# A change to a kernel

A Trainium2 kernel in raw Bass. Each change is traced through the code before it is run; then its result is given, and at the end why.

## The inputs

From the reference program:

~~~python
kernel_name = 'mk_seq_preln_d1_jaxref_r8_e315f4'
~~~

The reference program's inputs, by name, type and shape:

~~~text
L0_attn_x: float32 [1, 2048, 128]
L0_attn_W_in: float32 [576, 128]
L0_attn_dw_weight: float32 [256, 4]
L0_attn_dw_bias: float32 [256]
L0_attn_W_bc: float32 [4096, 256]
L0_attn_W_out: float32 [128, 256]
L0_attn_skip: float32 [256]
L0_attn_A_log: float32 [32, 32]
L0_attn_dt_bias: float32 [32]
L0_ffn_W1: float32 [512, 128]
L0_ffn_b1: float32 [512]
L0_ffn_W2: float32 [128, 512]
L0_ffn_b2: float32 [128]
L0_ffn_scale: float32 []
~~~

## The kernel

This version passes the check below. Parts that the changes do not touch are left out, as marked.

~~~python
from contextlib import ExitStack
import numpy as np
# ... lines 3 to 8 stand in the diff
T = 2048
DM = 128
DI = 256
NH = 32
NS = 32
DH = DI // NH
KC = 4
FF = 512
L = 32
TB = 256
NB = T // TB
CH = TB // L
G = NH // 4
GC = G * CH
HG = GC // 2
TT = T // P
NQ = 4
# ... lines 26 to 28 left out
DT_MIN, DT_MAX, K_MAX = 1e-4, 0.1, 0.5
FG = 4
# ... lines 31 to 38 stand in the diff
        w_bc = sb("w_bc", [P, 2, NQ * NH * NS])
        w_out = sb("w_out", [P, 2, DM])
        conv_w = sb("conv_w", [P, 2, KC])
# ... lines 42 to 49 stand in the diff
        one = sb("one", [P, 1])
        a_exp = sb("a_exp", [P, NS])
        ln_stats = sb("ln_stats", [P, TT, 6])
        ln_mv = sb("ln_mv", [P, TT, 2])
        ln_rstd = sb("ln_rstd", [P, TT])
        xnT = sb("xnT", [P, T])
        x1 = xnT[:, :].rearrange("p (i d) -> p i d", d=DM)
# ... lines 57 to 63 stand in the diff
        alpha = sb("alpha", [P, GC, L])
        rec_t = sb("rec_t", [P, 2, 2, HG])
        Z = sb("Z", [P, 2, GC, L + 1])
        S = sb("S", [P, 2, GC, L + 1])
        E = sb("E", [P, 2, GC, L])
        C = sb("C", [P, 2, GC, L])
        psi_end = sb("psi_end", [P, 2, 2, G, CH])
# ... lines 71 to 89 stand in the diff
        wv = w_bc[:, :, :].rearrange("p a b -> p (a b)")
        w1 = wv[:, 0:FF]
# ... lines 92 to 100 left out
        ps = ctx.enter_context(nc.psum_tensor("ps", [P, 8, 512], F32))
        psf = ps[:, :, :].rearrange("p b c -> p (b c)")
        def slot(gh):
            return psf[:, 1024 * gh:1024 * gh + 1024]
        def slot3(gh):
            return slot(gh).rearrange("p (a l) -> p a l", l=L)
# ... lines 107 to 110 left out
        pro = sem("pro")
        pro_act = sem("pro_act")
        pro_pe = sem("pro_pe")
        x4_stored = sem("x4_stored")
        x4_ready = sem("x4_ready")
        coef_mm = sem("coef_mm")
        d_out = sem("d_out")
# ... lines 118 to 121 left out
        coef_used = sem("coef_used")
        rec_m = sem("rec_m")
        rec_a = sem("rec_a")
        val_mm = sem("val_mm")
        vr_ready = sem("vr_ready")
        gate_ready = sem("gate_ready")
# ... lines 128 to 132 left out
        sq_ready = sem("sq_ready")
        raw_ready = sem("raw_ready")
# ... lines 135 to 143 stand in the diff
        ub_ready = sem("ub_ready")
        begun = sem("begun")
        clearing = sem("clearing")
# ... lines 147 to 152 stand in the diff
        vb_ready = sem("vb_ready")
        y_mm = sem("y_mm")
        yg_step = sem("yg_step")
        out_mm = sem("out_mm")
        x1_ready = sem("x1_ready")
# ... lines 158 to 163 left out
        h_ready = sem("h_ready")
        o_mm = sem("o_mm")
# ... lines 166 to 179 stand in the diff
        @block.sync
        def _(sp):
            sp.dma_start(xin, a["x"].rearrange("(i p) d -> p i d", p=P)).then_inc(x_loaded, 16)
            for dst, src in loads:
# ... lines 184 to 188 left out
            for half in range(2):
                sp.dma_start(w_bc[:, half, :], a["w_bc"][half]).then_inc(w_loaded, 16)
            xtiles = a["x"].rearrange("(b i p) d -> b p i d", i=2, p=P)
            x4_dram = a["x4"]
            sp.wait_ge(pro_act, PRO_ACT)
# ... lines 194 to 209 stand in the diff
            sp.dma_start(b2b, a["b2"].partition_broadcast(P)).then_inc(ffn_w, 16)
            sp.dma_start(b1, a["b1"]).then_inc(ffn_w, 16)
            sp.dma_start(scale, a["scale"].partition_broadcast(P)).then_inc(ffn_w, 16)
            sp.wait_ge(fv, FV_XN)
            sp.dma_start(lt[0:1, :].rearrange("o (t d) -> o t d", d=DM), xn2[1:17, 0, :]).then_inc(lt_moved, 16)
            yd = a["y"].rearrange("(i p) d -> p i d", p=P)
            for f in range(FG):
                sp.wait_ge(o_step, 2 * (f + 1))
                sp.dma_start(yd[:, 4 * f:4 * f + 4, :], yout[:, 4 * f:4 * f + 4, :]).then_inc(stored, 16)
# ... lines 219 to 241 stand in the diff
                        mm = pe.matmul(ps[:, 6 + k, TB * half:TB * half + TB], w_in[:, col:col + P],
                                       xnT[:, bass.ts(b, TB)], start=True, stop=True)
                    mm.then_inc(val_mm, 1)
            def bc_products(b):
                def sums(k):
                    q, gh = k // 2, k % 2
                    pe.wait_ge(sq_ready, 8 * b + k + 1)
                    for g4 in range(4):
                        g = 4 * gh + g4
                        mm = pe.matmul(ps[32 * q:32 * q + 32, 4, 0:TB], band[:, 28 - 4 * g:60 - 4 * g],
# ... lines 252 to 259 stand in the diff
                    if k >= 2:
                        pe.wait_ge(raw_ready, 8 * b + k - 1)
                    for g4 in range(4):
                        col = (q * G + 4 * gh + g4) * P
                        for half in range(2):
                            mm = pe.matmul(slot(gh)[:, TB * g4:TB * g4 + TB], w_bc[:, half, col:col + P],
                                           V[:, half, :], start=(half == 0), stop=(half == 1))
                    mm.then_inc(w_mm, 1)
                    if k >= 1:
# ... lines 269 to 323 stand in the diff
                        gc = g * CH + c
                        out = ps[32 * (g % 4):32 * (g % 4) + 32, 4, (g // 4) * TB + c * L:(g // 4) * TB + c * L + L]
                        pe.matmul(out, ub[:, gc, :], GM[:, gc, :], start=True, stop=False)
                        pe.matmul(out, vb[:, c % 2, 0, g, :], C[:, 0, gc, :], start=False, stop=False)
                        mm = pe.matmul(out, vb[:, c % 2, 1, g, :], C[:, 1, gc, :], start=False, stop=True)
                    mm.then_inc(y_mm, 1)
                pe.wait_ge(yg_step, 3 * b + 3)
                for i in range(2):
                    for half in range(2):
                        mm = pe.matmul(ps[:, 5, DM * i:DM * i + DM], YG[:, half, P * i:P * i + P], w_out[:, half, :],
# ... lines 334 to 339 left out
            for i in range(TT):
                pe.wait_ge(pro_act, 1 + i // 4 + 1)
                mm = pe.matmul(psf[:, 2048 + 64 * i:2048 + 64 * i + 64], xnT[:, P * i:P * i + P],
                               w_in[:, 2 * DI:], start=True, stop=True)
            mm.then_inc(pro_pe, 1)
            pe.wait_ge(pro, PRO_PAR)
            for i in range(TT):
# ... lines 347 to 366 stand in the diff
                pe.transpose(psf[:, DM * i:DM * i + DM], xn2[:, i, :], ident[:, :]).then_inc(fp, 1)
            pe.wait_ge(lt_moved, 16)
            pe.wait_ge(x1_ready, NB + 1)
# ... lines 370 to 373 left out
            for q in range(4):
                for r in range(4):
                    mm = pe.matmul(ps[:, 5, DM * q + 32 * r:DM * q + 32 * r + 32], token(10 + 2 * r),
# ... lines 377 to 387 left out
            def back(f):
                pe.wait_ge(h_ready, 4 * f + 4)
                if f >= 2:
                    pe.wait_ge(o_step, 2 * f - 3)
                for i in range(4):
                    for hb in range(4):
                        mm = pe.matmul(ps[:, 4 + f % 2, DM * i:DM * i + DM], hT[:, f % 2, hb, P * i:P * i + P],
                                       w2[:, hb, :], start=(hb == 0), stop=(hb == 3))
                mm.then_inc(o_mm, 1)
            hidden(0)
            for f in range(FG):
                if f + 1 < FG:
                    hidden(f + 1)
# ... lines 401 to 412 stand in the diff
                act.activation(pi[:, :, 1:], bt[:, :, 1:], ACT.Exp, scale=-1.0).then_inc(pi_ready, 1)
            def front(b):
# ... lines 415 to 423 left out
                for half in range(2):
                    act.activation(V[:, half, :], YG[:, half, :], ACT.Silu,
                                   bias=conv_b[:, half:half + 1]).then_inc(v_ready, 1)
                for k in range(8):
                    q, gh = k // 2, k % 2
# ... lines 429 to 459 stand in the diff
            for k in range(4):
                act.wait_ge(pro_pe, 4 * k + 4)
                act.activation(xnT[:, 512 * k:512 * k + 512], ps[:, k, :], ACT.Copy).then_inc(pro_act, 1)
            act.wait_ge(w_loaded, 16 * NLOAD)
# ... lines 464 to 481 stand in the diff
                act.wait_ge(fp, 4 * k + 4)
                act.activation(xn2T[:, 512 * k:512 * k + 512], ps[:, k, :], ACT.Copy).then_inc(fa, 1)
            for k in range(4 * FG):
# ... lines 485 to 488 left out
                act.activation(hT[:, f % 2, hb, :], ps[:, 6 + k % 2, :], ACT.Gelu,
# ... lines 490 to 517 stand in the diff
            pool.memset(S[:, 0, :, 0:1], 0.0).then_inc(zeroed, 1)
            pool.memset(S[:, 1, :, 0:1], 1.0).then_inc(zeroed, 1)
# ... lines 520 to 555 stand in the diff
                        for gh in range(2):
                            r = slice(HG * gh, HG * gh + HG)
                            if n:
                                dve.wait_ge(rec_a, REC * b + n - 2 + gh + 1)
                            m = coefs[:, r].unsqueeze(1).broadcast_to([P, 2, HG])
                            dve.tensor_tensor(rec_t[:, gh], m, src[:, :, r], ALU.mult).then_inc(rec_m, 1)
                        for gh in range(2):
                            r = slice(HG * gh, HG * gh + HG)
                            dve.wait_ge(rec_m, REC * b + n + gh + 1)
                            dve.tensor_tensor(dst[:, :, r, k + 1], dst[:, :, r, k], rec_t[:, gh],
                                              ALU.add if i else ALU.subtract).then_inc(rec_a, 1)
            def convolution(b):
# ... lines 568 to 571 left out
                for k in range(1, KC):
                    for half in range(2):
                        dve.wait_ge(conv_step, 8 * b + 2 * (k - 1) + half + 1)
                        dve.scalar_tensor_tensor(out=YG[:, half, :], in0=VR[:, half, k:k + TB],
                                                 scalar=conv_w[:, half, k:k + 1], in1=YG[:, half, :],
                                                 op0=ALU.mult, op1=ALU.add).then_inc(conv_step, 1)
                dve.wait_ge(conv_step, 8 * b + 8)
                dve.tensor_copy(VR[:, :, 0:KC - 1], VR[:, :, TB:]).then_inc(tail_ready, 1)
                dve.wait_ge(v_ready, 2 * b + 2)
                dve.transpose(VT[:, :].rearrange("p a b c -> p (a b c)"),
# ... lines 582 to 633 stand in the diff
                    dve.scalar_tensor_tensor(out=YG[:, half, :], in0=V[:, half, :], scalar=skip[:, half:half + 1],
                                             in1=ps[:, 4, TB * half:TB * half + TB], op0=ALU.mult,
                                             op1=ALU.add).then_inc(yg_step, 1)
                dve.wait_ge(yg_step, 3 * b + 2)
                dve.tensor_tensor(YG[:, :, :], YG[:, :, :], GS[:, :, :], ALU.mult).then_inc(yg_step, 1)
# ... lines 639 to 643 left out
            def link(ins):
                count[0] += 1
                ins.then_inc(pro, 1)
                dve.wait_ge(pro, count[0])
# ... lines 648 to 686 left out
            link(dve.tensor_copy(dt_again, dt))
            link(dve.tensor_tensor(dt2, dt, dt, ALU.mult))
            link(dve.tensor_scalar(w, w, 1.0, None, ALU.add))
# ... lines 690 to 730 stand in the diff
            dve.wait_ge(fv, 4)
            for i in range(TT):
                dve.tensor_scalar(xn2[:, i, :], x1[:, i, :], ln_mv[:, i, 0:1], ln_rstd[:, i:i + 1],
                                  ALU.subtract, ALU.mult).then_inc(fv, 1)
# ... lines 735 to 740 left out
            dve.tensor_tensor(x1, x1, b2b.unsqueeze(1).broadcast_to([P, TT, DM]), ALU.add).then_inc(fv, 1)
            dve.wait_ge(fv, FV_XN + 3)
            for f in range(FG):
                dve.wait_ge(o_mm, f + 1)
# ... lines 745 to 751 stand in the diff
    import numpy as _np
# ... lines 753 to 760 left out
    rows = _np.arange(P)
    cols = _np.arange(NH * NS)
    arrays = {
        "x": f["L0_attn_x"].reshape(T, DM), "w_in": win, "w_bc": wbc,
# ... lines 765 to 770 stand in the diff
        "band": (_np.arange(60)[None, :] == 28 + rows[:, None] // NS).astype(_np.float32),
        "ident": _np.eye(P, dtype=_np.float32),
        "causal": (rows[:, None] % L <= _np.arange(L)[None, :]).astype(_np.float32),
    }
    nc = _bacc.Bacc("TRN2", target_bir_lowering=False, num_devices=1)
    args, feed = {}, {}
    for name, shape in _SHAPES.items():
        arr = _np.ascontiguousarray(arrays[name])
        assert arr.shape == shape, (name, arr.shape, shape)
# ... lines 780 to 785 stand in the diff
    return r.results[0]["out_y"].reshape(1, T, DM)
~~~

## The check

Each version is built for the chip and then run in the instruction-level simulator with its race detector on. The run must end, and the outputs must be finite and agree with the reference within bounds. A version can fail by a data race, a semaphore race, a deadlock, NaN or inf, wrong values, a read of memory that it has not written, or a refusal by the build. The simulator fills memory that was never written with NaN and refuses most reads of bytes that still belong to an earlier tile.

## Change 1, to the kernel above

~~~diff
--- before.py
+++ after.py
@@ -3,6 +3,7 @@
 import concourse.bass as bass
 from concourse import mybir
 F32 = mybir.dt.float32
+BF16 = mybir.dt.bfloat16
 ALU = mybir.AluOpType
 ACT = mybir.ActivationFunctionType
 P = 128
@@ -31,8 +32,8 @@
 FT = T // FG
 def mixer_kernel(nc, a):
     with ExitStack() as ctx:
-        def sb(name, shape):
-            return ctx.enter_context(nc.sbuf_tensor(name, shape, F32))
+        def sb(name, shape, dt=F32):
+            return ctx.enter_context(nc.sbuf_tensor(name, shape, dt))
         def sem(name):
             return ctx.enter_context(nc.semaphore(name))
         w_in = sb("w_in", [P, 2 * DI + 2 * NH])
@@ -42,8 +43,9 @@
         conv_b = sb("conv_b", [P, 2])
         skip = sb("skip", [P, 2])
         dt_bias = sb("dt_bias", [P, NH])
-        sel = sb("sel", [P, NH * NS])
+        sel3 = sb("sel3", [3 * NH, NH * NS], BF16)
         coef = sb("coef", [P, NH * NS])
+        a_ch = sb("a_ch", [P, G])
         band = sb("band", [P, 60])
         ident = sb("ident", [P, P])
         causal = sb("causal", [P, L])
@@ -57,7 +59,12 @@
         x4 = sb("x4", [P, TB])
         xt = sb("xt", [P, 2, DM])
         raw = sb("raw", [P, NQ, GC, L])
+        x4b = sb("x4b", [3 * NH, TB], BF16)
         rt = sb("rt", [P, TB])
+        rt_hi = sb("rt_hi", [P, TB], BF16)
+        rt_mid = sb("rt_mid", [P, TB], BF16)
+        rt_lo = sb("rt_lo", [P, TB], BF16)
+        rt3 = sb("rt3", [3 * NH, NQ, TB], BF16)
         pd = sb("pd", [P, GC, L + 1])
         pi = sb("pi", [P, GC, L + 1])
         bt = sb("bt", [P, GC, L + 1])
@@ -71,19 +78,26 @@
         VR = sb("VR", [P, 2, TB + KC - 1])
         V = sb("V", [P, 2, TB])
         GS = sb("GS", [P, 2, TB])
-        VT = sb("VT", [P, 2, CH, L])
         YG = sb("YG", [P, 2, TB])
-        kin = sb("kin", [P, GC, 2, DH])
-        st = sb("st", [P, 2, 2, G, DH])
+        carry = sb("carry", [P, 2, G, DH])
         st_t = sb("st_t", [P, 2, G, DH])
         st_z = sb("st_z", [P, 2, G, DH])
         st_s = sb("st_s", [P, 2, G, DH])
         vb = sb("vb", [P, 2, 2, G, 4 * DH])
+        VT = YG[:, :, :].rearrange("p a (c l) -> p a c l", l=L)
+        raw_flat = raw[:, :].rearrange("p q a l -> p q (a l)")
+        kraw = [raw_flat[:, 0, 1024 * gh:1024 * gh + 512].rearrange("p (a m) -> p a m", m=4 * DH) for gh in range(2)]
+        kin = raw_flat[:, 2, 0:1024].rearrange("p (c k g d) -> p c k g d", c=CH, k=2, g=G)
+        hist = raw_flat[:, 3, 0:1024].rearrange("p (c k g d) -> p c k g d", c=CH, k=2, g=G)
+        st = [carry] + [hist[:, c] for c in range(1, CH)] + [carry]
         GM = raw[:, 0]
         ub = raw[:, 1]
         ET = raw[:, 2:4]
         sq = C[:, 0].rearrange("p a b -> p (a b)").rearrange("p (k c) -> p k c", k=2)
         xT4 = raw[:, 0].rearrange("p a b -> p (a b)")
+        xres = raw[:, 2].rearrange("p a b -> p (a b)")
+        xsplit = [raw[:, 1].rearrange("p a b -> p (a b)").bitcast(BF16)[:, T * k:T * k + T] for k in range(2)]
+        xsplit.append(raw[:, 3].rearrange("p a b -> p (a b)").bitcast(BF16)[:, 0:T])
         xin = E[:, 0].rearrange("p a b -> p (a b)").rearrange("p (i d) -> p i d", d=DM)
         par = C[:, :].rearrange("p a b c -> p (a b c)")[:, 0:TT * 4 * NH].rearrange("p (i k h) -> p i k h", k=4, h=NH)
         tmpf = C[:, :].rearrange("p a b c -> p (a b c)")[:, 2048:4096].rearrange("p (k i h) -> p k i h", k=4, h=NH)
@@ -135,9 +149,11 @@
         nrm_mm = sem("nrm_mm")
         root = sem("root")
         rt_step = sem("rt_step")
+        rt3_ready = sem("rt3_ready")
         r_mm = sem("r_mm")
         normed = sem("normed")
         ec = sem("ec")
+        ec_pool = sem("ec_pool")
         et_ready = sem("et_ready")
         psi_ready = sem("psi_ready")
         ub_zero = sem("ub_zero")
@@ -147,6 +163,7 @@
         g_mm = sem("g_mm")
         gm_ready = sem("gm_ready")
         k_mm = sem("k_mm")
+        kraw_ready = sem("kraw_ready")
         kin_ready = sem("kin_ready")
         st_step = sem("st_step")
         st_ready = sem("st_ready")
@@ -166,14 +183,16 @@
         o_step = sem("o_step")
         stored = sem("stored")
         REC = 2 * 2 * L
-        EC = 13
+        EC = 22
+        RT = 7
         PRO_XN = 2 * TT + 2 + 1
         PRO_EXP = 2 * TT + 2 + TT + 3
-        PRO_PAR = PRO_EXP + 22
-        PRO_ACT = 1 + 4 + 2 + 4
+        PRO_PAR = PRO_EXP + 21
+        PRO_SPLIT = PRO_PAR + 4
+        PRO_ACT = 1 + 4 + 3 + 4
         FV_XN = 4 + TT
         block = ctx.enter_context(nc.Block())
-        loads = [(w_in, a["w_in"]), (sel, a["sel"]), (band, a["band"]), (ident, a["ident"]),
+        loads = [(w_in, a["w_in"]), (coef, a["sel"]), (a_ch, a["A_ch"]), (band, a["band"]), (ident, a["ident"]),
                  (causal, a["causal"]), (conv_w, a["conv_w"]), (conv_b, a["conv_b"]), (skip, a["skip"]),
                  (w_out, a["w_out"])]
         NLOAD = len(loads) + 7
@@ -194,16 +213,31 @@
             sp.dma_start(x4_dram, xT4).then_inc(x4_stored, 16)
             sp.wait_ge(x4_stored, 16)
             x4_blocks = x4_dram.rearrange("p (b t) -> b p t", t=TB)
+            for k in range(3):
+                if k == 0:
+                    sp.wait_ge(pro, PRO_SPLIT)
+                sp.dma_start(a["x4b"][NH * k:NH * k + NH, :], xsplit[k][0:NH, :]).then_inc(x4_stored, 16)
+            sp.wait_ge(x4_stored, 64)
+            x4b_blocks = a["x4b"].rearrange("p (b t) -> b p t", t=TB)
             def block_rows(b):
                 sp.dma_start(x4[:, :], x4_blocks[b]).then_inc(x4_ready, 16)
+                sp.dma_start(x4b[:, :], x4b_blocks[b]).then_inc(x4_ready, 16)
                 sp.wait_ge(x_loaded, 16)
                 sp.wait_ge(x1_ready, b + 1)
                 sp.dma_start(xt[:, :, :], xtiles[b]).then_inc(xt_loaded, 16)
+            def scale_rows(b):
+                for k, part in enumerate((rt_hi, rt_mid, rt_lo)):
+                    sp.wait_ge(rt_step, RT * b + (4, 6, 7)[k])
+                    for q in range(NQ):
+                        sp.dma_start(rt3[NH * k:NH * k + NH, q, :],
+                                     part[NH * q:NH * q + NH, :]).then_inc(rt3_ready, 16)
             block_rows(0)
+            scale_rows(0)
             with sp.Fori(1, NB) as b:
-                sp.wait_ge(x4_stored, 16)
-                sp.wait_ge(rt_step, 3 * b)
+                sp.wait_ge(x4_stored, 64)
+                sp.wait_ge(coef_used, 10 * b)
                 block_rows(b)
+                scale_rows(b)
             sp.wait_ge(w_mm, 8 * NB)
             sp.dma_start(w1, a["w1"]).then_inc(ffn_w, 16)
             sp.dma_start(w2, a["w2"]).then_inc(ffn_w, 16)
@@ -219,23 +253,25 @@
             sp.wait_ge(stored, 16 * FG)
         @block.tensor
         def _(pe):
-            def coefficients(b):
-                pe.wait_ge(x4_ready, 16 * b + 16)
-                for kind, rows in enumerate((slice(64, 128), slice(32, 64), slice(0, 32))):
-                    for gh in range(2):
-                        if kind == 0:
-                            pe.wait_ge(normed, 8 * b)
-                        elif kind == 1:
-                            pe.wait_ge(d_out, 2 * b + gh + 1)
-                        else:
-                            pe.wait_ge(coef_used, 4 * b + gh + 1)
-                        for g4 in range(4):
-                            g = 4 * gh + g4
-                            mm = pe.matmul(slot(gh)[:, TB * g4:TB * g4 + TB], coef[rows, P * g:P * g + P],
-                                           x4[rows, :], start=True, stop=True)
-                        mm.then_inc(coef_mm, 1)
+            def d_rows(b):
+                pe.wait_ge(x4_ready, 32 * b + 32)
+                pe.wait_ge(normed, 8 * b)
+                for gh in range(2):
+                    for g4 in range(4):
+                        g = 4 * gh + g4
+                        mm = pe.matmul(slot(gh)[:, TB * g4:TB * g4 + TB], coef[:, P * g:P * g + P], x4[:, :],
+                                       start=True, stop=True)
+                    mm.then_inc(coef_mm, 1)
+            def dt_rows(b):
+                for gh in range(2):
+                    pe.wait_ge(d_out, 2 * b + gh + 1)
+                    for g4 in range(4):
+                        g = 4 * gh + g4
+                        mm = pe.matmul(slot(gh)[:, TB * g4:TB * g4 + TB], sel3[:, P * g:P * g + P], x4b[:, :],
+                                       start=True, stop=True)
+                    mm.then_inc(coef_mm, 1)
             def value_gate(b):
-                pe.wait_ge(gm_ready, 4 * b)
+                pe.wait_ge(gm_ready, 8 * b)
                 for k in range(2):
                     for half in range(2):
                         col = DI * k + P * half
@@ -252,8 +288,7 @@
                                        sq[:, k % 2, TB * g4:TB * g4 + TB], start=(g == 0), stop=(g == G - 1))
                     mm.then_inc(nrm_mm, 1)
                 pe.wait_ge(v_ready, 2 * b + 2)
-                pe.wait_ge(kin_ready, 4 * b)
-                pe.wait_ge(coef_used, 4 * b + 4)
+                pe.wait_ge(coef_used, 10 * b + 10)
                 pe.wait_ge(yg_step, 3 * b)
                 for k in range(8):
                     q, gh = k // 2, k % 2
@@ -269,55 +304,56 @@
                         sums(k - 1)
                 sums(7)
             def scales(b):
-                pe.wait_ge(rt_step, 3 * b + 3)
                 pe.wait_ge(raw_ready, 8 * b + 8)
+                pe.wait_ge(rt3_ready, 192 * (b + 1))
                 for k in range(8):
-                    q, gh = k // 2, k % 2
+                    gh, q = k // 4, k % 4
                     if k >= 2:
                         pe.wait_ge(normed, 8 * b + k - 1)
                     for g4 in range(4):
                         g = 4 * gh + g4
-                        mm = pe.matmul(slot(gh)[:, TB * g4:TB * g4 + TB], sel[32 * q:32 * q + 32, P * g:P * g + P],
-                                       rt[32 * q:32 * q + 32, :], start=True, stop=True)
+                        mm = pe.matmul(slot(k % 2)[:, TB * g4:TB * g4 + TB], sel3[:, P * g:P * g + P], rt3[:, q, :],
+                                       start=True, stop=True)
                     mm.then_inc(r_mm, 1)
-            def scores(b):
-                pe.wait_ge(ec, EC * b + EC)
-                pe.wait_ge(root, b + 1)
-                pe.wait_ge(x1_ready, b + 1)
-                pe.wait_ge(vr_ready, b + 1)
-                pe.wait_ge(gate_ready, b + 1)
+            def scores(b, gh):
+                pe.wait_ge(ec, EC * b + 11 * gh + 11)
+                pe.wait_ge(ec_pool, 6 * b + 3 * gh + 3)
+                pe.wait_ge(kraw_ready, 2 * b + gh + 1)
+                if gh == 0:
+                    pe.wait_ge(x1_ready, b + 1)
+                    pe.wait_ge(vr_ready, b + 1)
+                    pe.wait_ge(gate_ready, b + 1)
+                else:
+                    pe.wait_ge(gm_ready, 8 * b + 4)
                 pe.sem_inc(begun, 1)
-                for m in range(GC // 4):
+                for m in range(HG // 4):
                     for r in range(4):
                         for comp in range(2):
                             for j in range(4):
                                 bank = (j + r) % 4
-                                gc = (GC // 4) * bank + m
+                                gc = HG * gh + (HG // 4) * bank + m
                                 rows = slice(32 * j, 32 * j + 32)
                                 mm = pe.matmul(ps[rows, 4 + bank, L * m:L * m + L], E[rows, comp, gc, :],
                                                C[rows, comp, gc, :], start=(comp == 0), stop=(comp == 1))
                 mm.then_inc(g_mm, 1)
-            def chunk_inputs(b, last):
-                if last:
-                    pe.wait_ge(normed, 8 * b + 8)
+            def chunk_inputs(b, gh):
+                pe.wait_ge(et_ready, 4 * b + 2 * gh + 2)
+                pe.wait_ge(ub_ready, 32 * b + 16 * gh + 16)
+                if gh == 0:
+                    pe.wait_ge(root, b + 1)
                 else:
-                    pe.wait_ge(coef_used, 4 * b + 8)
-                pe.wait_ge(et_ready, 2 * b + 2)
-                pe.wait_ge(ub_ready, 16 * b + 16)
+                    pe.wait_ge(gm_ready, 8 * b + 4)
                 pe.sem_inc(begun, 1)
-                for m in range(GC // 4):
-                    for r in range(4):
-                        for comp in range(2):
-                            for j in range(4):
-                                bank = (j + r) % 4
-                                gc = (GC // 4) * bank + m
-                                rows = slice(32 * j, 32 * j + 32)
-                                col = 2 * DH * m + DH * comp
-                                mm = pe.matmul(ps[rows, bank, col:col + DH], ET[rows, comp, gc, :],
-                                               ub[rows, gc, DH * j:DH * j + DH], start=True, stop=True)
+                for c in range(CH):
+                    for comp in range(2):
+                        for g4 in range(4):
+                            gc = (4 * gh + g4) * CH + c
+                            col = 4 * DH * (2 * c + comp)
+                            mm = pe.matmul(ps[32 * g4:32 * g4 + 32, 4, col:col + 4 * DH], ET[:, comp, gc, :],
+                                           ub[:, gc, :], start=True, stop=True)
                 mm.then_inc(k_mm, 1)
             def outputs(b):
-                pe.wait_ge(gm_ready, 4 * b + 4)
+                pe.wait_ge(gm_ready, 8 * b + 8)
                 for c in range(CH):
                     pe.wait_ge(vb_ready, 32 * b + 4 * c + 5)
                     for g in range(G):
@@ -347,20 +383,25 @@
                 mm = pe.transpose(psf[:, P * i:P * i + P], par[:, i].rearrange("p k h -> p (k h)"), ident[:, :])
             mm.then_inc(pro_pe, 1)
             pe.wait_ge(pro_act, PRO_ACT)
-            coefficients(0)
+            d_rows(0)
+            dt_rows(0)
             value_gate(0)
             bc_products(0)
             scales(0)
             with pe.Fori(1, NB) as b:
-                coefficients(b)
-                scores(b - 1)
-                chunk_inputs(b - 1, False)
+                d_rows(b)
+                chunk_inputs(b - 1, 0)
+                scores(b - 1, 0)
+                dt_rows(b)
+                chunk_inputs(b - 1, 1)
+                scores(b - 1, 1)
                 outputs(b - 1)
                 value_gate(b)
                 bc_products(b)
                 scales(b)
-            scores(NB - 1)
-            chunk_inputs(NB - 1, True)
+            for gh in range(2):
+                chunk_inputs(NB - 1, gh)
+                scores(NB - 1, gh)
             outputs(NB - 1)
             for i in range(TT):
                 pe.wait_ge(fv, 4 + i + 1)
@@ -401,12 +442,13 @@
                 back(f)
         @block.scalar
         def _(act):
-            def coefficients(b):
+            def d_copies(b):
                 for gh in range(2):
-                    act.wait_ge(coef_mm, 6 * b + gh + 1)
+                    act.wait_ge(coef_mm, 4 * b + gh + 1)
                     if gh == 0:
                         act.wait_ge(rec_a, REC * b)
                     act.activation(bt[:, HG * gh:HG * gh + HG, 1:], slot3(gh), ACT.Copy).then_inc(d_out, 1)
+            def inverse_products(b):
                 act.wait_ge(pd_ready, b + 1)
                 act.activation(bt[:, :, 1:], pd[:, :, 1:], ACT.Ln).then_inc(ln_ready, 1)
                 act.wait_ge(ln_ready, b + 1)
@@ -429,31 +471,40 @@
                     act.wait_ge(w_mm, 8 * b + k + 1)
                     if k >= 2:
                         act.wait_ge(nrm_mm, 8 * b + k - 1)
+                    if k == 4:
+                        act.wait_ge(st_ready, 16 * b + 1)
                     act.activation(sq[:, k % 2, :], slot(gh), ACT.Square).then_inc(sq_ready, 1)
                     act.activation(raw[:, q, HG * gh:HG * gh + HG, :], slot3(gh), ACT.Copy).then_inc(raw_ready, 1)
                 act.wait_ge(nrm_mm, 8 * b + 8)
                 act.activation(rt[:, :], ps[:, 4, 0:TB], ACT.Sqrt).then_inc(root, 1)
-            def values(b):
-                act.wait_ge(ub_zero, b + 1)
+            def values(b, gh):
+                act.wait_ge(ub_zero, 2 * b + gh + 1)
                 act.wait_ge(vt_ready, b + 1)
-                ubv = ub.rearrange("p (e f c) m -> p e f c m", e=2, f=4)
                 for j in range(4):
                     for g4 in range(4):
-                        act.activation(ubv[32 * j:32 * j + 32, :, g4, :, DH * j:DH * j + DH],
-                                       VT[32 * g4:32 * g4 + 32, :, :, DH * j:DH * j + DH],
+                        gc = (4 * gh + g4) * CH
+                        act.activation(ub[32 * j:32 * j + 32, gc:gc + CH, DH * j:DH * j + DH],
+                                       VT[32 * g4:32 * g4 + 32, gh, :, DH * j:DH * j + DH],
                                        ACT.Copy).then_inc(ub_ready, 1)
-            def back(b):
-                act.wait_ge(k_mm, b + 1)
-                for i in range(4):
-                    act.activation(kin[:, 16 * i:16 * i + 16].rearrange("p a c d -> p (a c d)"), ps[:, i, 0:256],
-                                   ACT.Copy).then_inc(kin_ready, 1)
+            def input_copy(b, gh):
+                act.wait_ge(k_mm, 2 * b + gh + 1)
+                act.activation(kraw[gh], ps[:, 4, :].rearrange("p (a m) -> p a m", m=4 * DH),
+                               ACT.Copy).then_inc(kraw_ready, 1)
+            def input_moves(b, gh):
+                act.wait_ge(kraw_ready, 2 * b + gh + 1)
+                for j in range(4):
+                    for g4 in range(4):
+                        act.activation(kin[32 * j:32 * j + 32, :, :, 4 * gh + g4, :].rearrange("p c k d -> p (c k) d"),
+                                       kraw[gh][32 * g4:32 * g4 + 32, :, DH * j:DH * j + DH],
+                                       ACT.Copy).then_inc(kin_ready, 1)
+            def spread_states(b):
                 for c in range(CH):
                     act.wait_ge(st_ready, 16 * b + 2 * c + 1)
                     if c >= 2:
                         act.wait_ge(y_mm, 8 * b + c - 1)
                     for j in range(4):
                         rows = slice(32 * j, 32 * j + 32)
-                        act.activation(vb[rows, c % 2, :, :, DH * j:DH * j + DH], st[rows, c % 2],
+                        act.activation(vb[rows, c % 2, :, :, DH * j:DH * j + DH], st[c][rows],
                                        ACT.Copy).then_inc(vb_ready, 1)
             act.wait_ge(pro, 2 * TT + 1)
             act.activation(ln_rstd[:, :], ln_mv[:, :, 1], ACT.Sqrt).then_inc(pro_act, 1)
@@ -464,18 +515,31 @@
             act.wait_ge(pro, PRO_EXP)
             act.activation(tmpf[:, 0:2], tmpf[:, 2:4], ACT.Exp).then_inc(pro_act, 1)
             act.activation(a_exp[:, :], a_exp[:, :], ACT.Exp).then_inc(pro_act, 1)
+            act.activation(a_ch[:, :], a_ch[:, :], ACT.Exp).then_inc(pro_act, 1)
             act.wait_ge(pro_pe, TT + 2)
             for k in range(4):
                 act.activation(xT4[:, 512 * k:512 * k + 512], ps[:, k, :], ACT.Copy).then_inc(pro_act, 1)
-            coefficients(0)
+            d_copies(0)
+            inverse_products(0)
             front(0)
-            values(0)
+            values(0, 0)
             with act.Fori(1, NB) as b:
-                coefficients(b)
-                back(b - 1)
+                d_copies(b)
+                input_copy(b - 1, 0)
+                input_moves(b - 1, 0)
+                values(b - 1, 1)
+                inverse_products(b)
+                input_copy(b - 1, 1)
+                input_moves(b - 1, 1)
+                spread_states(b - 1)
                 front(b)
-                values(b)
-            back(NB - 1)
+                values(b, 0)
+            input_copy(NB - 1, 0)
+            input_moves(NB - 1, 0)
+            values(NB - 1, 1)
+            input_copy(NB - 1, 1)
+            input_moves(NB - 1, 1)
+            spread_states(NB - 1)
             act.wait_ge(fv, 2)
             act.activation(ln_rstd[:, :], ln_mv[:, :, 1], ACT.Sqrt).then_inc(fa, 1)
             for k in range(FG):
@@ -490,28 +554,35 @@
                                bias=b1[:, hb:hb + 1]).then_inc(h_ready, 1)
         @block.gpsimd
         def _(pool):
-            def clear_values(b):
-                pool.wait_ge(ec, EC * b + EC)
+            def sums(b, gh):
+                r = slice(HG * gh, HG * gh + HG)
+                pool.wait_ge(ec, EC * b + 11 * gh + 4)
+                pool.tensor_tensor(E[:, 1, r], C[:, 0, r], E[:, 1, r], ALU.subtract).then_inc(ec_pool, 1)
+                pool.wait_ge(ec, EC * b + 11 * gh + 6)
+                pool.tensor_tensor(E[:, 0, r], E[:, 0, r], C[:, 1, r], ALU.subtract).then_inc(ec_pool, 1)
+                pool.wait_ge(ec, EC * b + 11 * gh + 9)
+                pool.tensor_tensor(C[:, 0, r], C[:, 0, r], raw[:, 0, r], ALU.add).then_inc(ec_pool, 1)
+                pool.wait_ge(ec, EC * b + 11 * gh + 11)
                 pool.sem_inc(clearing, 1)
-                pool.memset(ub, 0.0).then_inc(ub_zero, 1)
+                pool.memset(ub[:, r], 0.0).then_inc(ub_zero, 1)
             def states(b):
-                pool.wait_ge(kin_ready, 4 * b + 4)
+                pool.wait_ge(kin_ready, 32 * b + 32)
                 pool.wait_ge(psi_ready, 2 * b + 2)
-                kv = kin[:, :].rearrange("p (g c) k d -> p c k g d", c=CH)
                 for c in range(CH):
                     pool.wait_ge(st_ready, 16 * b + 2 * c + 1)
-                    pool.tensor_tensor(st_t[:, :], st[:, c % 2], kv[:, c], ALU.add).then_inc(st_step, 1)
+                    pool.tensor_tensor(st_t[:, :], st[c][:, :], kin[:, c], ALU.add).then_inc(st_step, 1)
                     pool.wait_ge(st_step, 24 * b + 3 * c + 1)
                     for i, dst in enumerate((st_z, st_s)):
                         m = psi_end[:, i, :, :, c].unsqueeze(3).broadcast_to([P, 2, G, DH])
                         pool.tensor_tensor(dst[:, :], st_t[:, :], m, ALU.mult).then_inc(st_step, 1)
-                    pool.wait_ge(vb_ready, 32 * b + 4 * c + 1)
+                    if c == CH - 1:
+                        pool.wait_ge(vb_ready, 32 * b + 5)
                     for i, src in enumerate((st_z, st_s)):
                         pool.wait_ge(st_step, 24 * b + 3 * c + 2 + i)
-                        pool.tensor_tensor(st[:, (c + 1) % 2, i], src[:, 0], src[:, 1], ALU.add).then_inc(st_ready, 1)
+                        pool.tensor_tensor(st[c + 1][:, i], src[:, 0], src[:, 1], ALU.add).then_inc(st_ready, 1)
             pool.memset(bt[:, :, 0:1], 0.0).then_inc(zeroed, 1)
             pool.memset(VR[:, :, 0:KC - 1], 0.0).then_inc(zeroed, 1)
-            pool.memset(st[:, :], 0.0).then_inc(st_ready, 1)
+            pool.memset(carry[:, :], 0.0).then_inc(st_ready, 1)
             pool.memset(vb[:, :], 0.0).then_inc(vb_ready, 1)
             pool.memset(Z[:, 0, :, 0:1], 1.0).then_inc(zeroed, 1)
             pool.memset(Z[:, 1, :, 0:1], 0.0).then_inc(zeroed, 1)
@@ -520,36 +591,42 @@
             pool.memset(one[:, :], 1.0).then_inc(zeroed, 1)
             pool.wait_ge(zeroed, 7)
             pool.wait_ge(pro_act, PRO_ACT)
-            clear_values(0)
+            for gh in range(2):
+                sums(0, gh)
             with pool.Fori(1, NB) as b:
                 states(b - 1)
-                clear_values(b)
+                for gh in range(2):
+                    sums(b, gh)
             states(NB - 1)
         @block.vector
         def _(dve):
-            def coefficients(b):
+            def coefficients(b, between):
                 dve.wait_ge(d_out, 2 * b + 2)
-                dve.wait_ge(ec, EC * b)
                 dve.tensor_tensor_scan(pd[:, :, :].rearrange("p a l -> p (a l)"), bt[:, :, :].rearrange("p a l -> p (a l)"),
                                        one[:, 0:1].broadcast_to([P, GC * (L + 1)]), 1.0, ALU.mult, ALU.max
                                        ).then_inc(pd_ready, 1)
+                between()
                 dve.wait_ge(pi_ready, b + 1)
                 dve.tensor_tensor(bt[:, :, 1:], pd[:, :, 1:], pi[:, :, 1:], ALU.mult).then_inc(newton, 1)
-                for gh in range(2):
-                    r = slice(HG * gh, HG * gh + HG)
-                    dve.wait_ge(coef_mm, 6 * b + 3 + gh)
-                    dve.tensor_tensor(alpha[:, r], slot3(gh), pd[:, r, 0:L], ALU.mult).then_inc(coef_used, 1)
+                for g in range(G):
+                    r = slice(CH * g, CH * g + CH)
+                    if g % 4 == 0:
+                        dve.wait_ge(coef_mm, 4 * b + 3 + g // 4)
+                    dve.scalar_tensor_tensor(out=alpha[:, r], in0=slot3(g // 4)[:, CH * (g % 4):CH * (g % 4) + CH],
+                                             scalar=a_ch[:, g:g + 1], in1=pd[:, r, 0:L], op0=ALU.mult,
+                                             op1=ALU.mult).then_inc(coef_used, 1)
                 dve.wait_ge(newton, 2 * b + 1)
                 dve.scalar_tensor_tensor(out=pi[:, :, 1:], in0=bt[:, :, 1:], scalar=2.0, in1=pi[:, :, 1:],
                                          op0=ALU.subtract, op1=ALU.mult, reverse0=True).then_inc(newton, 1)
                 dve.wait_ge(newton, 2 * b + 2)
                 for gh in range(2):
                     r = slice(HG * gh, HG * gh + HG)
-                    dve.wait_ge(coef_mm, 6 * b + 5 + gh)
                     dve.tensor_tensor(bt[:, r, 1:], slot3(gh), pi[:, r, 1:], ALU.mult).then_inc(coef_used, 1)
-            def recursion(b):
-                dve.wait_ge(coef_used, 4 * b + 4)
+            def recursion(b, between):
+                dve.wait_ge(coef_used, 10 * b + 10)
                 for k in range(L):
+                    if k == 8:
+                        between()
                     for i, (coefs, src, dst) in enumerate(((alpha[:, :, k], S[:, :, :, k], Z),
                                                            (bt[:, :, k + 1], Z[:, :, :, k + 1], S))):
                         n = 4 * k + 2 * i
@@ -582,52 +659,67 @@
                               V[:, :, :].rearrange("p a b -> p (a b)")).then_inc(vt_ready, 1)
             def row_scales(b):
                 dve.wait_ge(root, b + 1)
-                dve.wait_ge(x4_ready, 16 * b + 16)
+                dve.wait_ge(x4_ready, 32 * b + 32)
+                n = RT * b
                 dve.tensor_scalar(rt[:, :], rt[:, :], NORM_EPS, None, ALU.add).then_inc(rt_step, 1)
-                dve.wait_ge(rt_step, 3 * b + 1)
+                dve.wait_ge(rt_step, n + 1)
                 dve.reciprocal(rt[:, :], rt[:, :]).then_inc(rt_step, 1)
-                dve.wait_ge(rt_step, 3 * b + 2)
+                dve.wait_ge(rt_step, n + 2)
                 dve.tensor_tensor(rt[0:64, :], rt[0:64, :], x4[0:64, :], ALU.mult).then_inc(rt_step, 1)
-            def chunk_operands(b):
-                for k in range(8):
-                    q, gh = k // 2, k % 2
-                    r = slice(HG * gh, HG * gh + HG)
-                    dve.wait_ge(r_mm, 8 * b + k + 1)
-                    dve.tensor_tensor(raw[:, q, r], raw[:, q, r], slot3(gh), ALU.mult).then_inc(normed, 1)
-                def step(out, x, y, op, after=0):
-                    dve.wait_ge(ec, EC * b + after)
+                dve.wait_ge(rt_step, n + 3)
+                dve.wait_ge(r_mm, 8 * b)
+                dve.tensor_copy(rt_hi[:, :], rt[:, :]).then_inc(rt_step, 1)
+                dve.wait_ge(rt_step, n + 4)
+                dve.tensor_tensor(rt[:, :], rt[:, :], rt_hi[:, :], ALU.subtract).then_inc(rt_step, 1)
+                dve.wait_ge(rt_step, n + 5)
+                dve.tensor_copy(rt_mid[:, :], rt[:, :]).then_inc(rt_step, 1)
+                dve.wait_ge(rt_step, n + 6)
+                dve.tensor_tensor(rt_lo[:, :], rt[:, :], rt_mid[:, :], ALU.subtract).then_inc(rt_step, 1)
+            def chunk_operands(b, gh):
+                r = slice(HG * gh, HG * gh + HG)
+                for q in range(4):
+                    dve.wait_ge(r_mm, 8 * b + 4 * gh + q + 1)
+                    dve.tensor_tensor(raw[:, q, r], raw[:, q, r], slot3(q % 2), ALU.mult).then_inc(normed, 1)
+                n, m = EC * b + 11 * gh, 6 * b + 3 * gh
+                def step(out, x, y, op=ALU.mult, after=0):
+                    if after:
+                        dve.wait_ge(ec, n + after)
                     dve.tensor_tensor(out, x, y, op).then_inc(ec, 1)
-                dve.wait_ge(normed, 8 * b + 8)
-                dve.wait_ge(rec_a, REC * b + REC)
-                bz, bx, cz, cx = (raw[:, q] for q in range(4))
-                step(bz, bz, pd[:, :, 0:L], ALU.mult)
-                step(cz, cz, pi[:, :, 1:], ALU.mult)
-                step(C[:, 0], bx, Z[:, 0, :, 1:], ALU.mult)
-                step(E[:, 0], bz, S[:, 1, :, 0:L], ALU.mult, 1)
-                step(E[:, 1], bz, S[:, 0, :, 0:L], ALU.mult, 1)
-                step(C[:, 1], bx, Z[:, 1, :, 1:], ALU.mult)
-                step(E[:, 1], C[:, 0], E[:, 1], ALU.subtract, 5)
-                step(E[:, 0], E[:, 0], C[:, 1], ALU.subtract, 6)
-                step(raw[:, 0], cx, S[:, 0, :, 1:], ALU.mult, 5)
-                step(C[:, 0], cz, Z[:, 0, :, 1:], ALU.mult, 7)
-                step(C[:, 1], cz, Z[:, 1, :, 1:], ALU.mult, 8)
-                step(raw[:, 1], cx, S[:, 1, :, 1:], ALU.mult, 6)
-                dve.wait_ge(ec, EC * b + 12)
-                dve.tensor_tensor(C[:, :].rearrange("p k a l -> p (k a l)"), C[:, :].rearrange("p k a l -> p (k a l)"),
-                                  raw[:, 0:2].rearrange("p k a l -> p (k a l)"), ALU.add).then_inc(ec, 1)
-                for comp in range(2):
-                    dve.transpose(ET[:, comp].rearrange("p a l -> p (a l)"),
-                                  E[:, comp].rearrange("p a l -> p (a l)")).then_inc(et_ready, 1)
-                dve.wait_ge(st_ready, 16 * b + 1)
-                pe2 = psi_end[:, :].rearrange("p i k g c -> p i k (g c)")
-                dve.tensor_tensor(pe2[:, 0], Z[:, :, :, L], pi[:, :, L].unsqueeze(1).broadcast_to([P, 2, GC]),
-                                  ALU.mult).then_inc(psi_ready, 1)
-                dve.tensor_copy(pe2[:, 1], S[:, :, :, L]).then_inc(psi_ready, 1)
-            def mask_scores(b):
-                dve.wait_ge(g_mm, b + 1)
+                bz, bx, cz, cx = (raw[:, q, r] for q in range(4))
+                p, q_, s_r, s_w = Z[:, 0, r, 1:], Z[:, 1, r, 1:], S[:, 0, r], S[:, 1, r]
+                if gh == 0:
+                    dve.wait_ge(rec_a, REC * b + REC)
+                dve.wait_ge(normed, 8 * b + 4 * gh + 4)
+                step(bz, bz, pd[:, r, 0:L])
+                step(cz, cz, pi[:, r, 1:])
+                step(C[:, 0, r], bx, p)
+                step(E[:, 1, r], bz, s_r[:, :, 0:L], after=1)
+                step(C[:, 1, r], bx, q_)
+                step(E[:, 0, r], bz, s_w[:, :, 0:L])
+                step(raw[:, 0, r], cx, s_r[:, :, 1:], after=6)
+                step(raw[:, 1, r], cx, s_w[:, :, 1:])
+                dve.wait_ge(ec_pool, m + 1)
+                step(C[:, 0, r], cz, p, after=2)
+                dve.wait_ge(ec_pool, m + 2)
+                step(C[:, 1, r], cz, q_)
+                for comp in (1, 0):
+                    dve.wait_ge(ec, n + 10)
+                    dve.transpose(ET[:, comp, r].rearrange("p a l -> p (a l)"),
+                                  E[:, comp, r].rearrange("p a l -> p (a l)")).then_inc(et_ready, 1)
+                step(C[:, 1, r], C[:, 1, r], raw[:, 1, r], ALU.add, after=10)
+                if gh == 1:
+                    dve.wait_ge(st_ready, 16 * b + 1)
+                    pe2 = psi_end[:, :].rearrange("p i k g c -> p i k (g c)")
+                    dve.tensor_tensor(pe2[:, 0], Z[:, :, :, L], pi[:, :, L].unsqueeze(1).broadcast_to([P, 2, GC]),
+                                      ALU.mult).then_inc(psi_ready, 1)
+                    dve.tensor_copy(pe2[:, 1], S[:, :, :, L]).then_inc(psi_ready, 1)
+            def mask_scores(b, gh):
+                dve.wait_ge(g_mm, 2 * b + gh + 1)
+                dve.wait_ge(kin_ready, 32 * b + 16 * gh + 16)
                 for i in range(4):
-                    dve.tensor_tensor(GM[:, 16 * i:16 * i + 16, :], ps[:, 4 + i, :].rearrange("p (a l) -> p a l", l=L),
-                                      causal[:, :].unsqueeze(1).broadcast_to([P, 16, L]), ALU.mult).then_inc(gm_ready, 1)
+                    gc = HG * gh + 8 * i
+                    dve.tensor_tensor(GM[:, gc:gc + 8, :], ps[:, 4 + i, 0:256].rearrange("p (a l) -> p a l", l=L),
+                                      causal[:, :].unsqueeze(1).broadcast_to([P, 8, L]), ALU.mult).then_inc(gm_ready, 1)
             def gated(b):
                 dve.wait_ge(y_mm, 8 * b + 8)
                 for half in range(2):
@@ -690,41 +782,47 @@
             link(dve.reciprocal(w, w))
             link(dve.tensor_tensor(w, w, dt, ALU.mult))
             link(dve.tensor_scalar(cc, w, K_MAX, 1.0, ALU.mult, ALU.add))
-            dve.wait_ge(pro_act, 1 + 4 + 2)
-            link(dve.tensor_copy(coef[0:32, :], sel[0:32, :]))
-            link(dve.tensor_copy(coef[96:128, :], sel[96:128, :]))
-            for r in (32, 64):
-                rows = slice(r, r + 32)
-                link(dve.tensor_tensor(coef[rows, :].rearrange("p (h n) -> p h n", n=NS),
-                                       sel[rows, :].rearrange("p (h n) -> p h n", n=NS),
-                                       a_exp[rows, :].unsqueeze(1).broadcast_to([32, NH, NS]), ALU.mult))
+            dve.wait_ge(pro_act, 1 + 4 + 3)
+            link(dve.tensor_copy(sel3[:, :], coef[0:96, :]))
+            link(dve.memset(coef[0:64, :], 0.0))
+            rows = slice(64, 96)
+            link(dve.tensor_tensor(coef[rows, :].rearrange("p (h n) -> p h n", n=NS),
+                                   coef[rows, :].rearrange("p (h n) -> p h n", n=NS),
+                                   a_exp[rows, :].unsqueeze(1).broadcast_to([32, NH, NS]), ALU.mult))
             assert count[0] == PRO_PAR, (count[0], PRO_PAR)
+            dve.wait_ge(pro_act, PRO_ACT)
+            link(dve.tensor_copy(xsplit[0][0:NH, :], xT4[0:NH, :]))
+            link(dve.tensor_tensor(xres[0:NH, :], xT4[0:NH, :], xsplit[0][0:NH, :], ALU.subtract))
+            link(dve.tensor_copy(xsplit[1][0:NH, :], xres[0:NH, :]))
+            link(dve.tensor_tensor(xsplit[2][0:NH, :], xres[0:NH, :], xsplit[1][0:NH, :], ALU.subtract))
             dve.wait_ge(zeroed, 7)
             dve.tensor_copy(VR[:, :, 0:KC - 1], VR[:, :, 0:KC - 1]).then_inc(tail_ready, 1)
             dve.sem_inc(x1_ready, 1)
-            coefficients(0)
-            recursion(0)
+            coefficients(0, lambda: None)
+            recursion(0, lambda: None)
             convolution(0)
             row_scales(0)
-            chunk_operands(0)
+            for gh in range(2):
+                chunk_operands(0, gh)
             with dve.Fori(1, NB) as b:
-                coefficients(b)
-                mask_scores(b - 1)
-                recursion(b)
+                coefficients(b, lambda: mask_scores(b - 1, 0))
+                recursion(b, lambda: mask_scores(b - 1, 1))
                 gated(b - 1)
                 convolution(b)
                 row_scales(b)
-                chunk_operands(b)
-            mask_scores(NB - 1)
+                for gh in range(2):
+                    chunk_operands(b, gh)
+            for gh in range(2):
+                mask_scores(NB - 1, gh)
             gated(NB - 1)
             dve.wait_ge(x1_ready, NB + 1)
             for i in range(TT):
                 ins = dve.bn_stats(ln_stats[:, i, :], x1[:, i, :])
                 ins.then_inc(pro, 1)
             for i in range(TT):
-                dve.wait_ge(pro, PRO_PAR + i + 1)
+                dve.wait_ge(pro, PRO_SPLIT + i + 1)
                 dve.bn_aggr(ln_mv[:, i, :], ln_stats[:, i, :]).then_inc(pro, 1)
-            dve.wait_ge(pro, PRO_PAR + 2 * TT)
+            dve.wait_ge(pro, PRO_SPLIT + 2 * TT)
             dve.tensor_scalar(ln_mv[:, :, 1], ln_mv[:, :, 1], LN_EPS, None, ALU.add).then_inc(fv, 2)
             dve.wait_ge(fa, 1)
             dve.reciprocal(ln_rstd[:, :], ln_rstd[:, :]).then_inc(fv, 2)
@@ -745,7 +843,7 @@
                 dve.tensor_tensor(yout[:, 4 * f:4 * f + 4, :], ps[:, 4 + f % 2, :].rearrange("p (i d) -> p i d", d=DM),
                                   x1[:, 4 * f:4 * f + 4, :], ALU.add).then_inc(o_step, 2)
 _SHAPES = {"x": (T, DM), "w_in": (DM, 2 * DI + 2 * NH), "w_bc": (2, P, NQ * NH * NS), "w_out": (P, 2, DM),
-           "conv_w": (P, 2, KC), "conv_b": (P, 2), "skip": (P, 2), "dt_bias": (NH,), "A_log": (NH, NS),
+           "conv_w": (P, 2, KC), "conv_b": (P, 2), "skip": (P, 2), "dt_bias": (NH,), "A_log": (NH, NS), "A_ch": (P, G),
            "w1": (DM, FF), "w2": (P, 4, DM), "b1": (P, 4), "b2": (DM,), "scale": (1,),
            "sel": (P, NH * NS), "band": (P, 60), "ident": (P, P), "causal": (P, L)}
 def kernel(**inputs):
@@ -765,6 +863,7 @@
         "w_out": f["L0_attn_W_out"].T.reshape(2, P, DM).swapaxes(0, 1),
         "conv_w": halves(f["L0_attn_dw_weight"]), "conv_b": halves(f["L0_attn_dw_bias"]),
         "skip": halves(f["L0_attn_skip"]), "dt_bias": f["L0_attn_dt_bias"], "A_log": f["L0_attn_A_log"],
+        "A_ch": f["L0_attn_A_log"].reshape(G, P).T,
         "w1": f["L0_ffn_W1"].T, "w2": f["L0_ffn_W2"].T.reshape(4, P, DM).swapaxes(0, 1),
         "b1": f["L0_ffn_b1"].reshape(4, P).T, "b2": f["L0_ffn_b2"], "scale": f["L0_ffn_scale"].reshape(1),
         "sel": (rows[:, None] % NH == cols[None, :] // NS).astype(_np.float32),
@@ -780,6 +879,7 @@
         feed[f"in_{name}"] = arr
         args[name] = nc.dram_tensor(f"in_{name}", shape, F32, kind="ExternalInput").ap()
     args["x4"] = nc.dram_tensor("x4_scratch", (P, T), F32, kind="Internal").ap()
+    args["x4b"] = nc.dram_tensor("x4b_scratch", (3 * NH, T), BF16, kind="Internal").ap()
     args["y"] = nc.dram_tensor("out_y", (T, DM), F32, kind="ExternalOutput").ap()
     mixer_kernel(nc, args)
     r = _run(nc, [feed], core_ids=[0])
~~~

### Trace

1. The hunks in order.
- BF16 and the `sb` dtype argument; buffers `sel3`, `a_ch`, `x4b`, `rt_hi/mid/lo`, `rt3`, `carry` added; `sel`, `VT`, `kin`, `st` removed.
- Views: `VT` on `YG`; `kraw`, `kin`, `hist`, `xres`, `xsplit` on `raw`.
- Semaphores `rt3_ready`, `ec_pool`, `kraw_ready`; constants EC=22, RT=7, `PRO_SPLIT`, `PRO_ACT`=12.
- SP: `x4b` spill and reload, `scale_rows`.
- PE: `d_rows`, `dt_rows`, `scales`, per-half `scores` and `chunk_inputs` (bank 4).
- ACT: `d_copies`, `input_copy`, `input_moves`, half `values`, `spread_states`.
- Pool: `sums`, `states`.
- DVE: `coefficients`, `row_scales`, `chunk_operands`, `mask_scores`, prologue split.
- Host: `A_ch` and the scratch tensor.

2. Space. G=8, CH=8, GC=64. Removed: 4096+2048+4096+1024 = 11264 B. Added: 2048+32+512+1536+2048+512 = 6688 B. Usage shrinks.

3. Prologue counts. `NLOAD` follows `len(loads)`. The coefficient links fall from four to three, matching 22 to 21. ACT gives 1+4+3+4 = 12. Is `coef` loaded when DVE copies it to `sel3`? `dve.wait_ge(pro_act, 8)` follows exps issued after `w_loaded`, so yes. The memset of `coef[0:64]` comes after the linked copy. The split adds 4 links, reads `xT4` after `PRO_ACT`, and the LN waits use `PRO_SPLIT`. Closed.

4. Who overwrites the split parts? ACT `front(0)` writes `raw` after `w_mm` 1. That needs PE past `x4_ready` 32, issued by SP after `x4_stored` 64 (16 + 3·16), and past `coef_used` 10, after DVE's splits. Reads of `xT4` and `xsplit` are therefore finished. All 96 DRAM rows are written before the reload.

5. `x4` reuse. `block_rows(b)` dropped `rt_step 3*b` and waits `coef_used, 10*b`. Does DVE's `rt[0:64]*x4` still protect x4? SP runs `scale_rows(b-1)` first, which waits `rt_step` 7(b-1)+7, beyond step 3. PE's reads precede `coef_used` 10b. Closed. `x4_ready` is 32 per block and is waited only at full totals; the next block's pair cannot be issued before both readers passed.

6. `rt3` handoff. Twelve DMAs at 16 give 192 per block; PE waits 192(b+1). The `row_scales` steps are add 1, reciprocal 2, multiply 3, hi 4, subtract 5, mid 6, lo 7, and SP waits 4, 6, 7. Can block 1 overwrite `rt_hi` or `rt3` while in use? DVE waits `r_mm, 8*b` before step 4; the matmuls behind it waited all 192 of block 0. Hence both DMA reads and PE reads are done. ACT's next `rt` write follows `nrm_mm` of the next block, after those scales. Closed.

7. Coefficient mathematics. `coef` has rows 0-63 zero, 64-95 scaled, 96-127 plain, so the 128-row product equals the old `kind == 0` one. `dt_rows` supplies dt through three bf16 parts with a 0/1 `sel3`; hi+mid+lo carries about 24 bits. Alpha multiplies by `a_ch[p,g]` = exp(A_log) at flat index 128g+p, the same channel. The lines naming `par` slots are left out, but `dt_again` copied from `dt` fits rows 32-63 equalling rows 0-31. `coef_mm` is 4 per block (waits 4b+1,2 and 4b+3,4); `coef_used` is 8+2=10. Counts agree.

8. `scales` order. k=0..7 gives gh=k//4, q=k%4, slot k%2; DVE reads `slot3(q % 2)` after `r_mm` 8b+4gh+q+1, the same slot. PE at k=2 waits normed 8b+1, at k=7 8b+6. Correct.

9. `chunk_operands`, half 0, n=22b. Pool's first subtract waits 4 (steps 3 and 4 made C0 and E1); the second waits 6; step 7 overwrites `bz` after 6, past its last reader. Step 8 replaces `bx` after steps 3 and 5. Step 9 rewrites C0 after `ec_pool` m+1; step 10 rewrites C1 after m+2. Pool's third waits 9 and adds raw0. The transposes into raw 2 and 3 wait 10, past the last `cz` and `cx` reads. Step 11 makes 11, and Pool clears `ub[:, r]` only then. 22 per block and 6 `ec_pool` match. The two producers use separate semaphores.

10. Raw overlays. `kraw[0]` lies in raw0 floats 0-511. Is Pool's third add finished before ACT writes there? `k_mm` needs `ub_ready`, which needs `ub_zero` from a later Pool memset; Pool's per-core order covers the same partitions. `kin` and `hist` use floats 0-1023 of raw2 and raw3, exactly half 0 of ET, read before `k_mm` 2b+1; half 1 starts at 1024. GM waits `kin_ready` 32b+16gh+16, so kraw was consumed. `front(b)` at k=4 waits `st_ready` 16b+1, after all `states(b-1)`. Hist is read by ACT before its own overwrite, and the reads are covered: PE's `outputs(b-1)` waits their `vb_ready`, and ACT waits `w_mm` from PE's later matmuls. Closed.

11. Carry. c=7 writes `carry` after `vb_ready` 32b+5: one from the memset, four from the c=0 spread. Good. `psi_end` is guarded by `st_ready` 16b+1.

12. Chunk matmul values. ub is zero outside column block j on rows j, so the K=128 product gives head j in columns 8j..8j+7 at partitions 32·g4. `input_moves` sends row band g4, block j, to band j, g=4gh+g4. `(c k)` has strides 128 and 64 and collapses. Values come out right.

13. PSUM bank 4. chunk 0 waits root; scores 0 waits `kraw_ready`; chunk 1 waits gm 8b+4; scores 1 waits both; outputs wait gm 8b+8. Scores use columns 0-255 of banks 4-7, with gc=32gh+8·bank+m matching the mask reads. `value_gate` waits gm 8b. Start flags on a finished group harm nothing. The row bands keep different quadrants, so row tiles never share a bank quadrant.

14. VT on YG. The transpose waits `v_ready` 2b+2, after Silu read YG. Gated writes YG after `y_mm`, behind `ub_ready` 32(b+1), so both halves of VT were read.

15. Deadlock, middle trip b=3. PE d_rows, then ACT d_copies; PE chunk 0 has ub 80 from the preceding trip; ACT copy and moves; PE scores 0; DVE masks between scan and Newton; ACT values(2,1) uses Pool clears from before; ACT inverse; PE chunk 1; ACT copy 1; PE scores 1; DVE masks at k=8; Pool states and ACT spread; outputs. No cycle. The epilogue has the same order. `begun` and `clearing` now count higher; no printed line waits on them.

16. Weighing. No fault is found. The riskiest new access is ACT's `kraw` and `kin` writing over raw while ET and Pool's addend live there; `ub_zero` before `k_mm`, and the half split, close it. What remains is in left-out lines and builder acceptance of the bitcast views. A pass is expected.

Verdict before the run: it passes the check (chance of passing: 83 in 100).

### Result

The version passed the check.

## Why change 1 passed

A near version failed with a data race:

~~~text
RaceCondition: Single-core race (core 0)
WRITE(raw) without proper synchronization with prior op READ(raw) which is Pool instruction #58, but this WRITE is only synchronized with Pool instructions through #57.
Prior Instruction I-3297 :  PL TensorTensor wait:S[st_ready]>=R[Pool_tmp_3294] out=[dt.float32@st_t_set:[[128, 128], [1, 128]]] in=[dt.float32@raw_set+7040:[[8192, 128], [1, 128]], dt.float32@raw_set+4992:[[8192, 128], [1, 128]]] op=AluOpType.add  update:S[st_step]++1
Current Instruction I-2938 : ACT Activation out=[dt.float32@raw_set+4096:[[8192, 128], [1, 1024]]] in=[dt.float32@ps_set:[[4096, 128], [1, 1024]], 0, 1, 0] func=ActivationFunctionType.Copy  update:S[raw_ready]++1
~~~

From that version to this one:

~~~diff
--- before.py
+++ after.py
@@ -472,4 +472,6 @@
                     if k >= 2:
                         act.wait_ge(nrm_mm, 8 * b + k - 1)
+                    if k == 4:
+                        act.wait_ge(st_ready, 16 * b + 1)
                     act.activation(sq[:, k % 2, :], slot(gh), ACT.Square).then_inc(sq_ready, 1)
                     act.activation(raw[:, q, HG * gh:HG * gh + HG, :], slot3(gh), ACT.Copy).then_inc(raw_ready, 1)
~~~

The sharpest risk is the new storage of `kin` and `hist` inside `raw`. `kin` is floats 0-1023 of quarter 2 and `hist` lies in the same range of quarter 3. `front(b)` overwrites quarter 2 at k=4 and quarter 3 at k=6, while Pool's `states(b - 1)` may still be reading them.

The line that holds is `act.wait_ge(st_ready, 16 * b + 1)` under `if k == 4:`. The opening memset gives one count and each block gives 16. That value is reached only when the c=7 sums into `carry` are finished. They wait on `st_step`, so the c=7 add that read `hist` and `kin` is finished too.

The near version lacks only these two lines. Its message names the pair. Pool's add reads `raw` at +7040 (6144+896, `hist` c=7) and +4992 (4096+896, `kin` c=7). ACT's copy writes 1024 floats from 4096. ACT's last earlier wait on `st_ready`, in `spread_states(b - 1)` at c=7, is for 16b-1. That covers states through c=6 but not the c=7 add, which fits the message's "only synchronized with Pool instructions through #57".

The deciding rule comes from the code and the message: a write needs a semaphore path from every earlier reader on another engine. The Trainium skill's overview likewise says that engines synchronize only through semaphores.

The trace in hindsight. The forecast was right. Step 10 decided it: it names `front(b)` at k=4, the value `st_ready` 16b+1, and that this comes after all of `states(b-1)`. It did not work out that `spread_states` alone leaves the c=7 add uncovered.

Step 7 rested on left-out lines for the order of the `par` slots; the pass settles in the simulator that the values agree within the bounds. It also settles the two doubts of step 16, the left-out lines and the build's acceptance of the bitcast views. Step 16 ranked the writes of `kraw` and `kin` as riskiest, whereas the near run broke at the later overwrite of `kin`. No chip run is shown.

To carry over. When buffers are moved into views of a larger reused one, check the next block's overwrite against the last reader on every engine, and count whether the writer's latest wait covers the final loop trip or stops one short.
